# A change to a kernel

A Trainium2 kernel in Tile for eight cores. Each change is traced through the code before it is run; then its result is given, and at the end why.

## The inputs

From the reference program:

~~~python
kernel_name = 'mk_decoder_postln_d1_seqx_r8_25c900'
~~~

The reference program's inputs, by name, type and shape, before any split over the cores:

~~~text
x: bfloat16 [8, 256, 256]
ctx_512: bfloat16 [8, 64, 64]
L0_attn_Wq: bfloat16 [256, 256]
L0_attn_bq: bfloat16 [256]
L0_attn_Wk: bfloat16 [256, 256]
L0_attn_bk: bfloat16 [256]
L0_attn_Wv: bfloat16 [256, 256]
L0_attn_bv: bfloat16 [256]
L0_attn_Wo: bfloat16 [256, 256]
L0_attn_bo: bfloat16 [256]
L0_attn_latent_keys: bfloat16 [64, 256]
L0_xattn_Wq: bfloat16 [2048, 256]
L0_xattn_w_kc_q: bfloat16 [16, 128, 192]
L0_xattn_w_kc_kv: bfloat16 [16, 128, 64]
L0_xattn_W_qr: bfloat16 [16, 192, 64]
L0_xattn_W_kr: bfloat16 [16, 64, 64]
L0_xattn_Wo: bfloat16 [256, 2048]
L0_ffn_w1: bfloat16 [1024, 256]
L0_ffn_g1: bfloat16 [256]
L0_ffn_w2: bfloat16 [1024, 256]
L0_ffn_g2: bfloat16 [256]
L0_ffn_w3: bfloat16 [256, 1024]
L0_ffn_g3: bfloat16 [1024]
~~~

## The kernel

This version passes the check below.

~~~python
import math
import numpy as np
import concourse.bass as bass
import concourse.tile as tile
from concourse import mybir
BF = mybir.dt.bfloat16
F32 = mybir.dt.float32
A = mybir.AluOpType
AF = mybir.ActivationFunctionType
X = mybir.AxisListType.X
ALL = ("core_a", "core_b", "hbm")
FP16 = mybir.dt.float16
OFF = 1536.0
ATH = 0.5 * math.log(3.0)
ORDER = """
*6 Q Q Q Q S0 W S0 W S1 S0 W S0 W K C S0 S0 *3 W S1 S0 S1 S0 S0 *3 L S1 S1 *2 L S1 A0 L A0 S1 L S1 S1 L A0 L A1 A0 A1
*4 K A0 F A1 F K K A1 K K A1 F F
X0 X0 X0 X0 K K X0 K K X1 X0 X1 X0 X1 X1 X0 X1 F X1 X0 X1 X0 *4 X1 X1 silu
H0 X1 *3 H0 *3 H0 H1 H0 H1 H0 H1 H0 H1 H0 H1 H1 H1
"""
def input_shard_spec():
    return {
        "x": (ALL, None, None),
        "ctx_512": (ALL, None, None),
        "L0_xattn_Wq": (ALL, None),
        "L0_xattn_w_kc_q": (ALL, None, None),
        "L0_xattn_w_kc_kv": (ALL, None, None),
        "L0_xattn_W_qr": (ALL, None, None),
        "L0_xattn_W_kr": (ALL, None, None),
        "L0_xattn_Wo": (None, ALL),
        "L0_ffn_w1": (ALL, None),
        "L0_ffn_w2": (ALL, None),
        "L0_ffn_w3": (None, ALL),
    }
def _consts():
    p = np.arange(128)
    ident = np.eye(128)
    bdm = 0.25 * (p[:, None] // 16 == np.arange(8)[None, :])
    hh = p // 64
    h16 = np.arange(16)[None, :]
    same = p[:, None] % 16 == h16
    selx = -1.0 * (same & (p[:, None] < 32))
    selt = -0.5 * (same & (p[:, None] >= 32) & (p[:, None] < 64))
    seln = -1.0 * (same & ((p[:, None] < 16) | ((p[:, None] >= 32) & (p[:, None] < 48))))
    sd = np.stack([(h16 == (2 * j + hh)[:, None]) for j in range(8)], 1).reshape(128, 128)
    return np.concatenate([ident, bdm, selx, selt, seln, sd], 1).astype(np.float32)
def _rope():
    inv = 1.0 / 10000.0 ** (np.arange(0, 64, 2, dtype=np.float32) / np.float32(64))
    f = np.arange(64, dtype=np.float32)[:, None] * inv[None, :]
    sin = np.repeat(np.sin(f), 2, axis=-1)
    cos = np.repeat(np.cos(f), 2, axis=-1)
    sin[:, :32] *= -1.0
    return np.concatenate([cos, sin], 1).astype(np.float32)
def kernel(tc, ins, outs):
    nc = tc.nc
    V, S, G, T, SY = nc.vector, nc.scalar, nc.gpsimd, nc.tensor, nc.sync
    import ml_dtypes
    cdat = nc.inline_tensor(_consts().astype(ml_dtypes.bfloat16), name="cst")
    rdat = nc.inline_tensor(_rope(), name="ropet")
    groups = [list(range(8))]
    with (
        tc.sbuf_pool(name="sb", bufs=1) as sb,
        tc.sbuf_pool(name="wk", bufs=2) as wk,
        tc.psum_pool(name="ps", bufs=3) as ps,
    ):
        heat = [0]
        def bank(tag, dt=F32):
            w = 512 if dt == F32 else 1024
            b = ps.tile([128, w], dt, tag="bank_" + tag, name="bank_" + tag, bufs=2 if tag == "w" else 3)
            for _ in range(heat[0]):
                T.matmul(b[:].bitcast(F32), warm[:, 0:128], warm[:], start=True, stop=True)
            heat[0] = 0
            return b
        TG = ("a", "b")
        S.preload_act_table_set("natural_log_exp_and_others")
        def load(eng, name, shape, src, dt=BF):
            t = sb.tile(shape, dt, name=name)
            eng.dma_start(out=t[:], in_=src)
            return t
        cst = load(SY, "cst_sb", [128, 312], cdat[:, :])
        xs = load(S, "xs", [128, 2, 256], ins["x"][0].rearrange("(t p) d -> p t d", p=128))
        wq = load(SY, "wq", [128, 2, 256], ins["L0_attn_Wq"].rearrange("(t p) d -> p t d", p=128))
        lat = load(S, "lat", [64, 256], ins["L0_attn_latent_keys"][:, :])
        bqv = sb.tile([128, 2, 2], BF, name="bqv")
        SY.dma_start(out=bqv[:, 0, :], in_=ins["L0_attn_bq"].rearrange("(t p) -> p t", p=128))
        xwq = load(G, "xwq", [128, 2, 256], ins["L0_xattn_Wq"].rearrange("(h k) d -> k h d", h=2))
        wkq = load(G, "wkq", [128, 2, 192], ins["L0_xattn_w_kc_q"].rearrange("h k q -> k h q"))
        wkr = load(S, "wkr", [64, 2, 64], ins["L0_xattn_W_kr"].rearrange("h c r -> c h r"))
        wqr = load(S, "wqr", [96, 4, 64], ins["L0_xattn_W_qr"].rearrange("h (c q) r -> q (h c) r", c=2))
        xwo = load(SY, "xwo", [128, 2, 256], ins["L0_xattn_Wo"].rearrange("(t p) k -> p t k", p=128))
        wkv = load(G, "wkv", [128, 2, 64], ins["L0_xattn_w_kc_kv"].rearrange("h k c -> k h c"))
        wo = load(SY, "wo", [128, 2, 256], ins["L0_attn_Wo"].rearrange("(t p) d -> p t d", p=128))
        kv = load(SY, "kv", [64, 64], ins["ctx_512"][0])
        rope = load(SY, "rope", [64, 128], rdat[:, :], F32)
        wv = load(SY, "wv", [128, 2, 256], ins["L0_attn_Wv"].rearrange("(t p) d -> p t d", p=128))
        wn = sb.tile([128, 3, 256], BF, name="wn")
        SY.dma_start(out=wn[:, 0, :], in_=ins["L0_ffn_w1"][:, :])
        SY.dma_start(out=wn[:, 1, :], in_=ins["L0_ffn_w2"][:, :])
        SY.dma_start(
            out=wn[:, 2, :].rearrange("p (t h) -> p t h", t=2),
            in_=ins["L0_ffn_w3"].rearrange("(t p) h -> p t h", p=128),
        )
        SY.dma_start(out=bqv[:, 1, :], in_=ins["L0_attn_bv"].rearrange("(t p) -> p t", p=128))
        bo = load(SY, "bo", [128, 256], ins["L0_attn_bo"][:].partition_broadcast(128))
        g12 = sb.tile([128, 2, 256], BF, name="g12")
        SY.dma_start(out=g12[:, 0, :], in_=ins["L0_ffn_g1"][:].partition_broadcast(128))
        SY.dma_start(out=g12[:, 1, :], in_=ins["L0_ffn_g2"][:].partition_broadcast(128))
        g3 = load(SY, "g3", [128, 1024], ins["L0_ffn_g3"][:].partition_broadcast(128))
        ident = cst[:, 0:128]
        bdm = cst[:, 128:136]
        m_x = cst[:, 136:152]
        m_t = cst[:, 152:168]
        m_n = cst[:, 168:184]
        m_sd = cst[:, 184:312].rearrange("p (j h) -> p j h", j=8)
        def const(shape, val, dt=F32, name="k", eng=None):
            t = sb.tile(shape, dt, name=name)
            (eng or G).memset(t[:], val)
            return t
        def bc(ap, n):
            return ap.unsqueeze(2).to_broadcast([ap.shape[0], ap.shape[1], n])
        warm = const([128, 512], 0.0, BF, name="warm", eng=V)
        ones_f = const([128, 128], 1.0, name="ones_f", eng=V)
        asr = const([128, 4], 0.0, name="asr", eng=V)
        eps5 = const([128, 1], 1e-5, name="eps5", eng=V)
        off = const([128, 1], OFF, name="off", eng=V)
        noff = const([128, 1], -OFF, name="noff", eng=V)
        wkrT = const([128, 128], 0.0, BF, name="wkrT", eng=V)
        KB = const([128, 128], 0.0, BF, name="KB", eng=V)
        sts = [const([128, 128], 0.0, BF, name=f"st{i}", eng=V) for i in range(4)]
        lds = [const([128, 128], 0.0, BF, name=f"lds{i}", eng=V) for i in range(2)]
        mhalf = const([128, 1], -0.5, name="mhalf")
        selx = sb.tile([128, 16, 64], BF, name="selx")
        selt = sb.tile([128, 16, 64], BF, name="selt")
        seln = sb.tile([128, 16, 64], BF, name="seln")
        seld = sb.tile([128, 8, 8, 16], BF, name="seld")
        id16 = sb.tile([128, 128], FP16, name="id16")
        gma = sb.tile([128, 8, 512], BF, name="gma")
        asa = sb.tile([1, 8, 4], F32, name="asa")
        twa = sb.tile([128, 8, 768], BF, name="twa")
        oa = sb.tile([128, 2, 8, 256], BF, name="oa")
        def evac(eng, dst, src):
            (eng.copy if eng is S else eng.tensor_copy)(dst, src)
        def tr(dst, src, n=128):
            T.transpose(dst, src, ident[0:n, 0:n])
        def tr4(src, tag, eng, name):
            dst = sb.tile([128, 2, 256], BF, name=name)
            b = bank(tag, BF)
            for t in range(2):
                for c in range(2):
                    tr(b[:, c * 256 + t * 128:c * 256 + t * 128 + 128], src[:, t, c * 128:(c + 1) * 128])
            evac(eng, dst[:].rearrange("p c n -> p (c n)"), b[:, 0:512])
            return dst
        st_ = {}
        BD = sb.tile([128, 2, 8, 64], BF, name="BD")
        bqf = sb.tile([128, 2], F32, name="bqf")
        QT = sb.tile([128, 2, 256], BF, name="QT")
        sT = sb.tile([128, 2, 128], BF, name="sT")
        gm = sb.tile([128, 2, 256], BF, name="gm")
        a1 = sb.tile([96, 4, 256], BF, name="a1")
        a2 = sb.tile([128, 256], BF, name="a2")
        xwoT = sb.tile([128, 2, 256], BF, name="xwoT")
        asum = sb.tile([128, 3], F32, name="asum")
        wT = sb.tile([128, 3, 256], BF, name="wT")
        wvo = sb.tile([128, 2, 256], BF, name="wvo")
        LW = sb.tile([128, 8, 256], BF, name="LW")
        PT = sb.tile([128, 8, 256], BF, name="PT")
        x1h = sb.tile([128, 2, 256], BF, name="x1h")
        x1l = sb.tile([128, 2, 256], BF, name="x1l")
        x1T = sb.tile([128, 2, 256], BF, name="x1T")
        kr = sb.tile([64, 2, 64], BF, name="kr")
        k1 = sb.tile([64, 64], F32, name="k1")
        k2 = sb.tile([64, 64], F32, name="k2")
        GK = sb.tile([128, 2, 1024], BF, name="GK")
        VM = sb.tile([128, 8, 256], BF, name="VM")
        sm = sb.tile([128, 4], F32, name="sm")
        sw = sb.tile([128, 3], F32, name="sw")
        th = sb.tile([128, 3], F32, name="th")
        nth = sb.tile([128, 3], F32, name="nth")
        la = sb.tile([128, 2, 3], F32, name="la")
        alp = sb.tile([128, 3], F32, name="alp")
        tw = sb.tile([128, 3, 256], BF, name="tw")
        x2 = sb.tile([128, 2, 256], F32, name="x2")
        xqT = sb.tile([128, 2, 2, 256], BF, name="xqT")
        xo = sb.tile([128, 2, 256], BF, name="xo")
        def send(i, dst, src):
            recv = cc.sems[i]
            inc = cc.remote_dma_broadcast_einops(dst, src, remote_sem=recv, repeat="R p f -> S p R f")
            cc.wait_inc(recv, inc, acquire=[dst])
        def gen_q():
            st_["xT"] = tr4(xs, "a", V, "xT")
            V.tensor_copy(bqf[:], bqv[:, 0, :])
            yield
            wqT = tr4(wq, "b", S, "wqT")
            yield
            b = bank("w", BF)
            for g in range(2):
                tr(b[:, g * 64:g * 64 + 64], lat[:, g * 128:(g + 1) * 128], 64)
            for g in range(2):
                V.tensor_tensor(
                    BD[:, g], b[:, g * 64:g * 64 + 64].unsqueeze(1).to_broadcast([128, 8, 64]), bc(bdm, 64), A.mult
                )
            yield
            for g in range(2):
                b = bank("a")
                for c in range(2):
                    T.matmul(b[:, 0:256], wqT[:, c, g * 128:(g + 1) * 128], st_["xT"][:, c, :],
                             start=(c == 0), stop=(c == 1))
                if g == 0:
                    S.activation(QT[:, g, :], b[:, 0:256], AF.Identity, bias=bqf[:, g:g + 1])
                else:
                    V.tensor_scalar(QT[:, g, :], b[:, 0:256], bqf[:, g:g + 1], None, A.add)
            yield
        def gen_s(t):
            v8 = wk.tile([128, 16, 8], F32, name="v8")
            bb = []
            for g in range(2):
                b = bank(TG[t])
                bb.append(b)
                T.matmul(b[:], QT[:, g, t * 128:(t + 1) * 128],
                         BD[:, g].rearrange("p h l -> p (h l)"), start=True, stop=True)
            yield
            for g in range(2):
                for u in range(2):
                    for h in range(4 * u, 4 * u + 4):
                        V.max(out=v8[:, g * 8 + h, :], in_=bb[g][:, h * 64:(h + 1) * 64])
                    yield
            d4 = wk.tile([128, 16, 4], F32, name="d4")
            V.tensor_tensor(d4[:], v8[:, :, 0:4], v8[:, :, 0:1].to_broadcast([128, 16, 4]), A.subtract)
            cm = wk.tile([128, 2, 16], F32, name="cm")
            V.tensor_tensor(cm[:, 1, :], v8[:, :, 3], v8[:, :, 4], A.add)
            e4 = wk.tile([128, 16, 4], F32, name="e4")
            S.activation(e4[:], d4[:], AF.Exp)
            yield
            s4 = wk.tile([128, 16], F32, name="s4")
            V.tensor_reduce(s4[:], e4[:], axis=X, op=A.add)
            l4 = wk.tile([128, 16], F32, name="l4")
            S.activation(l4[:], s4[:], AF.Ln)
            yield
            V.tensor_tensor(cm[:, 0, :], v8[:, :, 0], l4[:], A.add)
            st4 = sts[t][:, 0:64].rearrange("p (a b h) -> p a b h", a=2, b=2)
            V.tensor_copy(st4[:, :, 0, :], cm[:])
            V.tensor_tensor(st4[:, :, 1, :], cm[:], st4[:, :, 0, :], A.subtract)
            yield
            b = bank(TG[t], BF)
            tr(b[:, 0:128], sts[t][:])
            S.copy(sT[:, t, :], b[:, 0:128])
            yield
        def gen_w():
            for h in range(2):
                b = bank("w")
                for c in range(2):
                    T.matmul(b[0:96, c * 256:(c + 1) * 256], wkq[:, h, c * 96:(c + 1) * 96], xwq[:, h, :],
                             start=True, stop=True)
                S.copy(a1[:, 2 * h:2 * h + 2, :].rearrange("p c n -> p (c n)"), b[0:96, :])
                yield
            b = bank("b", BF)
            tr(b[:, 0:64], wkr[:].rearrange("c h r -> c (h r)"), 64)
            for h in range(2):
                hs = slice(h * 64, (h + 1) * 64)
                S.copy(wkrT[hs, h * 64:(h + 1) * 64], b[hs, 0:64])
            yield
            b = bank("w", BF)
            for h in range(2):
                for t in range(2):
                    tr(b[:, h * 256 + t * 128:h * 256 + t * 128 + 128], xwo[:, t, h * 128:(h + 1) * 128])
            S.copy(xwoT[:].rearrange("p c n -> p (c n)"), b[:, 0:512])
            yield
            b = bank("w")
            for h in range(2):
                hs = slice(h * 64, (h + 1) * 64)
                for c in range(2):
                    T.matmul(b[hs, 0:256], wqr[:, 2 * h + c, :], a1[:, 2 * h + c, :], start=(c == 0), stop=(c == 1))
            S.copy(a2[:], b[:, 0:256])
            b = bank("w")
            for h in range(2):
                T.matmul(b[h * 64:(h + 1) * 64, 256:512], wkv[:, h, :], xwoT[:, h, :], start=True, stop=True)
            T.matmul(b[:, 0:256], wkrT[:], a2[:], start=True, stop=True)
            S.copy(gm[:].rearrange("p a n -> p (a n)"), b[:])
            send(0, gma[:], gm[:].rearrange("p a n -> p (a n)"))
            yield
        def gen_f():
            V.tensor_reduce(asum[:], wn[:], axis=X, op=A.add, apply_absolute_value=True)
            b = bank("w")
            T.matmul(b[:, 0:3], ones_f[:], asum[:], start=True, stop=True)
            V.tensor_copy(asr[:, 0:3], b[:, 0:3])
            send(1, asa[:], asr[0:1, :])
            yield
            b = bank("w", BF)
            for i in range(2):
                for c in range(2):
                    tr(b[:, (i * 2 + c) * 128:(i * 2 + c + 1) * 128], wn[:, i, c * 128:(c + 1) * 128])
            for c in range(2):
                tr(b[:, (4 + c) * 128:(5 + c) * 128], wn[:, 2, c * 128:(c + 1) * 128])
            V.tensor_copy(wT[:].rearrange("p c n -> p (c n)"), b[:, 0:768])
            yield
            b = bank("w")
            T.matmul(b[:, 0:32], ones_f[0:1, :], asa[:].rearrange("p r f -> p (r f)"), start=True, stop=True)
            V.tensor_reduce(sm[:], b[:, 0:32].rearrange("p (r f) -> p f r", r=8), axis=X, op=A.add)
            G.tensor_scalar(sw[:], sm[:, 0:3], 1.0 / (1024 * 256), None, A.mult)
            G.tensor_scalar(th[:], sw[:], 1e-8, ATH, A.add, A.mult)
            G.tensor_scalar(nth[:], th[:], -1.0, None, A.mult)
            yield
            for i in range(3):
                lt = wk.tile([128, 256], BF, name="lt")
                V.tensor_scalar(lt[:], wT[:, i, :], nth[:, i:i + 1], None, A.is_lt)
                V.scalar_tensor_tensor(tw[:, i, :], wT[:, i, :], th[:, i:i + 1], lt[:], A.is_gt, A.subtract)
            send(2, twa[:], tw[:].rearrange("p a n -> p (a n)"))
            yield
            S.activation(la[:, 0, :], sw[:], AF.Ln, bias=1.0)
            S.activation(la[:, 1, :], sw[:], AF.Ln, bias=1.0, scale=-1.0)
            G.tensor_tensor(alp[:], la[:, 0, :], la[:, 1, :], A.subtract)
            G.tensor_scalar(alp[:], alp[:], 0.5 / 127.0, None, A.mult)
            yield
        def gen_l():
            woT = st_["woT"] = tr4(wo, "w", S, "woT")
            yield
            b = bank("w")
            for c in range(2):
                for i in range(2):
                    T.matmul(b[:, c * 256:(c + 1) * 256], wv[:, i, c * 128:(c + 1) * 128], woT[:, i, :],
                             start=(i == 0), stop=(i == 1))
            S.copy(wvo[:].rearrange("p c n -> p (c n)"), b[:])
            yield
            for jj in range(4):
                b = bank("w")
                for k in range(2):
                    j = jj * 2 + k
                    T.matmul(b[:, k * 256:(k + 1) * 256],
                             BD[:, j // 4, (j % 4) * 2:(j % 4) * 2 + 2, :].rearrange("p h l -> p (h l)"),
                             woT[:, j // 4, :], start=True, stop=True)
                dst = LW[:, jj * 2:jj * 2 + 2, :].rearrange("p j n -> p (j n)")
                if jj % 2:
                    V.tensor_scalar(dst, b[:], 4.0, None, A.mult)
                else:
                    S.mul(dst, b[:], 4.0)
                yield
        def gen_a(t):
            tk = slice(t * 128, (t + 1) * 128)
            y = None
            for q in range(2):
                be = bank(TG[t])
                bt = bank(TG[t])
                for bb, sel in ((be, selx), (bt, selt)):
                    for k in range(4):
                        j = q * 4 + k
                        lh = BD[:, q, 2 * k:2 * k + 2, :].rearrange("p h l -> p (h l)")
                        T.matmul(bb[:, k * 128:(k + 1) * 128], lh, QT[:, q, tk], start=True, stop=False)
                        T.matmul(bb[:, k * 128:(k + 1) * 128],
                                 sel[:, 2 * j:2 * j + 2, :].rearrange("p h l -> p (h l)"),
                                 sT[:, t, :], start=False, stop=True)
                ex = wk.tile([128, 4, 128], BF, name="ex")
                S.activation(ex[:].rearrange("p a b -> p (a b)"), be[:], AF.Exp)
                V.scalar_tensor_tensor(
                    PT[:, q * 4:q * 4 + 4, tk], bt[:].rearrange("p (a b) -> p a b", a=4), 0.0,
                    ex[:], A.is_ge, A.mult)
                yield
            y = bank(TG[t])
            o = y[:, 0:256]
            T.matmul(o, ident, bo[:], start=True, stop=False)
            for i in range(2):
                T.matmul(o, bqv[:, 1, i:i + 1].to_broadcast([128, 128]), st_["woT"][:, i, :], start=False, stop=False)
            T.matmul(o, ident, xs[:, t, :], start=False, stop=False)
            for c in range(2):
                T.matmul(o, st_["xT"][:, c, tk], wvo[:, c, :], start=False, stop=False)
            for j in range(4):
                T.matmul(o, PT[:, j, tk], LW[:, j, :], start=False, stop=False)
            yield
            for j in range(4, 8):
                T.matmul(o, PT[:, j, tk], LW[:, j, :], start=False, stop=(j == 7))
            mv = bn(o)
            ln = wk.tile([128, 1], F32, name="ln")
            S.activation(ln[:], mv[:, 1:2], AF.Ln, bias=eps5[:])
            rs = wk.tile([128, 1], F32, name="rs1")
            S.activation(rs[:], ln[:], AF.Exp, scale=-0.5)
            V.tensor_scalar(x1h[:, t, :], o, mv[:, 0:1], rs[:], A.subtract, A.mult)
            yield
            b = bank(TG[t], BF)
            for c in range(2):
                tr(b[:, c * 128:c * 128 + 128], x1h[:, t, c * 128:(c + 1) * 128])
            S.copy(x1T[:, :, tk], b[:, 0:256].rearrange("p (c n) -> p c n", c=2))
            nm = affine(mv, rs, "nm1")
            xf = wk.tile([128, 256], F32, name="xf")
            S.activation(xf[:], o, AF.Identity, bias=nm[:], scale=rs[:])
            G.tensor_tensor(x1l[:, t, :], xf[:], x1h[:, t, :], A.subtract)
            yield
        def bn(src):
            st6 = wk.tile([128, 6], F32, name="st6")
            V.bn_stats(st6[:], src)
            mv = wk.tile([128, 2], F32, name="mv")
            V.bn_aggr(mv[:], st6[:])
            return mv
        def rsqrt(name, var, mul, add):
            ve = wk.tile([128, 1], F32, name=name + "v")
            G.tensor_scalar(ve[:], var, mul, add, A.mult, A.add)
            rs = wk.tile([128, 1], F32, name=name)
            G.tensor_tensor(rs[:], ve[:], mhalf[:], A.pow)
            return rs
        def affine(mv, rs, name):
            nm = wk.tile([128, 1], F32, name=name)
            G.tensor_scalar(nm[:], mv[:, 0:1], rs[:], -1.0, A.mult, A.mult)
            return nm
        def gen_k():
            G.tensor_tensor(k1[:], kv[:], rope[:, 0:64], A.mult)
            G.tensor_tensor(k2[:, 0:32], kv[:, 32:64], rope[:, 64:96], A.mult)
            G.tensor_tensor(k2[:, 32:64], kv[:, 0:32], rope[:, 96:128], A.mult)
            G.tensor_tensor(kr[:], k1[:].unsqueeze(1).to_broadcast([64, 2, 64]),
                            k2[:].unsqueeze(1).to_broadcast([64, 2, 64]), A.add)
            yield
            b = bank("w", BF)
            tr(b[:, 0:64], kr[:].rearrange("l h c -> l (h c)"), 64)
            for h in range(2):
                hs = slice(h * 64, (h + 1) * 64)
                S.copy(KB[hs, h * 64:(h + 1) * 64], b[hs, 0:64])
            yield
            for q in range(2):
                for c in range(2):
                    b = bank("w")
                    for k in range(4):
                        j = q * 4 + k
                        T.matmul(b[:, k * 128:(k + 1) * 128], gma[:, j, c * 128:(c + 1) * 128], KB[:],
                                 start=True, stop=True)
                    evac(V if c else S, GK[:, c, q * 512:(q + 1) * 512], b[:])
                    yield
            for jj in range(4):
                b = bank("w")
                T.matmul(b[:], KB[:], gma[:, 2 * jj:2 * jj + 2, 256:512], start=True, stop=True)
                S.copy(VM[:, 2 * jj:2 * jj + 2, :].rearrange("p j n -> p (j n)"), b[:])
                yield
        def gen_x(t):
            tk = slice(t * 128, (t + 1) * 128)
            st = sts[2 + t]
            bs = []
            for q in range(2):
                b = bank(TG[t])
                for c in range(2):
                    T.matmul(b[:], x1T[:, c, tk], GK[:, c, q * 512:(q + 1) * 512], start=(c == 0), stop=(c == 1))
                V.tensor_reduce(st[:, q * 8:q * 8 + 8], b[:].rearrange("p (h l) -> p h l", h=8), axis=X, op=A.max)
            yield
            b = bank(TG[t], BF)
            mT = wk.tile([128, 128], BF, name="mT")
            E = wk.tile([128, 8, 128], BF, name="E")
            for q in range(2):
                bs.append(bank(TG[t]))
                for k in range(4):
                    j = q * 4 + k
                    for c in range(2):
                        T.matmul(bs[q][:, k * 128:(k + 1) * 128], GK[:, c, j * 128:(j + 1) * 128], x1T[:, c, tk],
                                 start=(c == 0 and k == 0), stop=False, skip_group_check=True)
                yield
            tr(b[:, 0:128], st[:])
            S.copy(mT[:], b[:, 0:128])
            yield
            for q in range(2):
                for k in range(4):
                    j = q * 4 + k
                    T.matmul(bs[q][:, k * 128:(k + 1) * 128],
                             selx[:, 2 * j:2 * j + 2, :].rearrange("p h l -> p (h l)"), mT[:],
                             start=False, stop=True, skip_group_check=True)
                S.activation(E[:, q * 4:q * 4 + 4, :].rearrange("p a b -> p (a b)"), bs[q][:], AF.Exp)
            yield
            b = bank(TG[t])
            for j in range(8):
                T.matmul(b[:, 0:128], seld[:, j].rearrange("p a h -> p (a h)"), E[:, j, :],
                         start=(j == 0), stop=(j == 7))
            ld = wk.tile([128, 128], F32, name="ld")
            S.activation(ld[:], b[:, 0:128], AF.Ln)
            V.tensor_copy(lds[t][0:64, :], ld[0:64, :])
            V.tensor_tensor(lds[t][32:64, :], ld[32:64, :], lds[t][32:64, :], A.subtract)
            yield
            P2 = wk.tile([128, 8, 128], BF, name="P2")
            for q in range(2):
                for k in range(4):
                    j = q * 4 + k
                    T.matmul(bs[q][:, k * 128:(k + 1) * 128],
                             seln[:, 2 * j:2 * j + 2, :].rearrange("p h l -> p (h l)"), lds[t][:],
                             start=False, stop=True, skip_group_check=True)
                S.activation(P2[:, q * 4:q * 4 + 4, :].rearrange("p a b -> p (a b)"), bs[q][:], AF.Exp)
            yield
            b = bank(TG[t])
            y = b[:, 0:256]
            T.matmul(y, ident, x1h[:, t, :], start=True, stop=False)
            T.matmul(y, ident, x1l[:, t, :], start=False, stop=False)
            for j in range(8):
                T.matmul(y, P2[:, j, :], VM[:, j, :], start=False, stop=(j == 7))
            mv = bn(y)
            rr = rsqrt("rr", mv[:, 1:2], 1.0 + 1e-8, 1e-13)
            xg = wk.tile([128, 2, 256], F32, name="xg")
            for i in range(2):
                V.scalar_tensor_tensor(xg[:, i, :], y, mv[:, 0:1], g12[:, i, :], A.subtract, A.mult)
            mx = wk.tile([128, 2], F32, name="mx")
            V.tensor_reduce(mx[:], xg[:], axis=X, op=A.max, apply_absolute_value=True)
            rs = rsqrt("rs2", mv[:, 1:2], 1.0, 1e-5)
            nm = affine(mv, rs, "nm2")
            yield
            cl = wk.tile([128, 2], F32, name="cl")
            V.tensor_scalar(cl[:], mx[:], rr[:], 1e-4, A.mult, A.max)
            rc = wk.tile([128, 2], F32, name="rc")
            V.reciprocal(rc[:], cl[:])
            cs = wk.tile([128, 2], F32, name="cs")
            V.tensor_scalar(cs[:], rc[:], rr[:], 127.0, A.mult, A.mult)
            dd = wk.tile([128, 2], F32, name="dd")
            G.tensor_tensor(dd[:], cl[:], alp[:, 0:2], A.mult)
            z = wk.tile([128, 2, 256], FP16, name="z")
            zc = wk.tile([128, 2, 256], FP16, name="zc")
            for i in range(2):
                V.tensor_scalar(z[:, i, :], xg[:, i, :], cs[:, i:i + 1], OFF, A.mult, A.add)
            V.tensor_scalar(zc[:], z[:], OFF - 128.0, OFF + 127.0, A.max, A.min)
            S.activation(x2[:, t, :], y, AF.Identity, bias=nm[:], scale=rs[:])
            st_["dd", t] = dd
            yield
            b = bank(TG[t], FP16)
            for i in range(2):
                for c in range(2):
                    T.transpose(b[:, (i * 2 + c) * 128:(i * 2 + c + 1) * 128], zc[:, i, c * 128:(c + 1) * 128], id16[:])
            for i in range(2):
                (V.tensor_scalar(xqT[:, i, :, tk], b[:, i * 256:(i + 1) * 256].rearrange("p (c n) -> p c n", c=2),
                                 -OFF, None, A.add) if i == 0 else
                 S.activation(xqT[:, i, :, tk], b[:, i * 256:(i + 1) * 256].rearrange("p (c n) -> p c n", c=2),
                              AF.Identity, bias=noff[:]))
            yield
        def gen_ff(t):
            tk = slice(t * 128, (t + 1) * 128)
            dd = st_["dd", t]
            h = wk.tile([128, 1024], F32, name="h")
            ss = wk.tile([128, 2], F32, name="ss")
            hg = wk.tile([128, 1024], F32, name="hg")
            mxh = wk.tile([128, 2], F32, name="mxh")
            for q in range(2):
                hs = slice(q * 512, (q + 1) * 512)
                p = (bank(TG[t]), bank("w"))
                for i in range(2):
                    for c in range(2):
                        T.matmul(p[i][:], xqT[:, i, c, tk],
                                 twa[:, q * 4:q * 4 + 4, i * 256 + c * 128:i * 256 + c * 128 + 128],
                                 start=(c == 0), stop=(c == 1))
                a = wk.tile([128, 512], F32, name="a")
                S.activation(a[:], p[0][:], AF.Silu, scale=dd[:, 0:1])
                V.scalar_tensor_tensor(h[:, hs], a[:], dd[:, 1:2], p[1][:], A.mult, A.mult)
                yield
                sq = wk.tile([128, 512], BF, name="sq")
                S.activation(sq[:], h[:, hs], AF.Square, accum_out=ss[:, q:q + 1])
                (V if q else G).tensor_tensor(hg[:, hs], h[:, hs], g3[:, hs], A.mult)
            for q in range(2):
                V.tensor_reduce(mxh[:, q:q + 1], hg[:, q * 512:(q + 1) * 512], axis=X, op=A.max,
                                apply_absolute_value=True)
            mh = wk.tile([128, 1], F32, name="mh")
            V.tensor_tensor(mh[:], mxh[:, 0:1], mxh[:, 1:2], A.max)
            s1 = wk.tile([128, 1], F32, name="s1")
            G.tensor_tensor(s1[:], ss[:, 0:1], ss[:, 1:2], A.add)
            r = rsqrt("r2", s1[:], 1.0 / 1024, 1e-8)
            yield
            cl = wk.tile([128, 1], F32, name="cl2")
            V.tensor_scalar(cl[:], mh[:], r[:], 1e-4, A.mult, A.max)
            rc = wk.tile([128, 1], F32, name="rc2")
            V.reciprocal(rc[:], cl[:])
            cs = wk.tile([128, 1], F32, name="cs2")
            V.tensor_scalar(cs[:], rc[:], r[:], 127.0, A.mult, A.mult)
            d3 = wk.tile([128, 1], F32, name="d3")
            G.tensor_tensor(d3[:], cl[:], alp[:, 2:3], A.mult)
            z = wk.tile([128, 1024], FP16, name="z2")
            zc = wk.tile([128, 1024], FP16, name="zc2")
            S.activation(z[:, 0:512], hg[:, 0:512], AF.Identity, bias=off[:], scale=cs[:])
            V.tensor_scalar(z[:, 512:1024], hg[:, 512:1024], cs[:], OFF, A.mult, A.add)
            for q in (1, 0):
                V.tensor_scalar(zc[:, q * 512:(q + 1) * 512], z[:, q * 512:(q + 1) * 512],
                                OFF - 128.0, OFF + 127.0, A.max, A.min)
            yield
            hqT = wk.tile([128, 8, 128], BF, name="hqT")
            for q in (1, 0):
                b = bank(TG[t], FP16)
                for k in range(4):
                    T.transpose(b[:, k * 128:(k + 1) * 128], zc[:, (q * 4 + k) * 128:(q * 4 + k + 1) * 128], id16[:])
                dst = hqT[:, q * 4:q * 4 + 4, :].rearrange("p a b -> p (a b)")
                if q:
                    V.tensor_scalar(dst, b[:, 0:512], -OFF, None, A.add)
                else:
                    S.activation(dst, b[:, 0:512], AF.Identity, bias=noff[:])
            yield
            b = bank(TG[t])
            o = b[:, 0:256]
            for n, k in enumerate((4, 5, 6, 7, 0, 1, 2, 3)):
                T.matmul(o, hqT[:, k, :], twa[:, k, 512:768], start=(n == 0), stop=(n == 7))
            y = wk.tile([128, 256], F32, name="y")
            V.scalar_tensor_tensor(y[:], o, d3[:], x2[:, t, :], A.mult, A.add)
            mv = bn(y[:])
            rs = rsqrt("rs3", mv[:, 1:2], 1.0, 1e-5)
            yield
            V.tensor_scalar(xo[:, t, :], y[:], mv[:, 0:1], rs[:], A.subtract, A.mult)
            send(3 + t, oa[:, t], xo[:, t, :])
            SY.dma_start(out=ov[t], in_=oa[:, t])
            yield
        ov = outs[0][:, :, :].rearrange("b (t p) d -> t p b d", p=128)
        gens = {}
        mk = {"Q": gen_q, "W": gen_w, "F": gen_f, "L": gen_l, "K": gen_k}
        for t in "01":
            mk["S" + t] = lambda t=int(t): gen_s(t)
            mk["A" + t] = lambda t=int(t): gen_a(t)
            mk["X" + t] = lambda t=int(t): gen_x(t)
            mk["H" + t] = lambda t=int(t): gen_ff(t)
        with tc.collective(
            replica_groups=groups, shared_outs=[gma[:], asa[:], twa[:], oa[:, 0], oa[:, 1]], sems=5
        ) as cc:
            G.tensor_copy(selx[:], bc(m_x, 64))
            G.tensor_copy(selt[:], bc(m_t, 64))
            with tc.manual_schedule(engines={mybir.EngineType.PE, mybir.EngineType.Activation,
                                             mybir.EngineType.DVE, mybir.EngineType.Pool}):
                for tok in ORDER.split():
                    if tok == "C":
                        G.tensor_copy(seln[:], bc(m_n, 64))
                        G.tensor_copy(seld[:], m_sd.unsqueeze(2).to_broadcast([128, 8, 8, 16]))
                        G.tensor_copy(id16[:], ident)
                    elif tok[0] == "*":
                        heat[0] = int(tok[1:])
                    elif tok == "silu":
                        S.preload_act_table_set("silu_and_others")
                    else:
                        if tok not in gens:
                            gens[tok] = mk[tok]()
                        next(gens[tok])
~~~

## The check

Each version is built for the chip and then run in the instruction-level simulator with its race detector on. The run must end, and the outputs must be finite and agree with the reference within bounds. A version can fail by a data race, a semaphore race, a deadlock, NaN or inf, wrong values, a read of memory that it has not written, or a refusal by the build. The simulator fills memory that was never written with NaN and refuses most reads of bytes that still belong to an earlier tile. Tile gives a tile its slot at its first write; tiles of one tag take their slots in the order in which the code first writes them, while other ready work may be reordered; a deadlock over slots is found when the kernel is built.

## Change 1, to the kernel above

~~~diff
--- before.py
+++ after.py
@@ -13,10 +13,10 @@
 OFF = 1536.0
 ATH = 0.5 * math.log(3.0)
 ORDER = """
-*6 Q Q Q Q S0 W S0 W S1 S0 W S0 W K C S0 S0 *3 W S1 S0 S1 S0 S0 *3 L S1 S1 *2 L S1 A0 L A0 S1 L S1 S1 L A0 L A1 A0 A1
-*4 K A0 F A1 F K K A1 K K A1 F F
-X0 X0 X0 X0 K K X0 K K X1 X0 X1 X0 X1 X1 X0 X1 F X1 X0 X1 X0 *4 X1 X1 silu
-H0 X1 *3 H0 *3 H0 H1 H0 H1 H0 H1 H0 H1 H0 H1 H1 H1
+*6 Q Q Q Q S0 W S0 W S1 S0 W S0 W K C K S0 S0 W L S1 S0 W S1 S0 L S0 L S1 S1 S1 L F A0 L S1 A0 S1 L S1 A0 A1 A0 A1 F
+K K A0 A1 K K A1 K K K K A1
+X0 X0 X0 F F X0 X1 X0 X1 X0 X1 X1 X0 X1 F X1 X0 X1 X0 X1 X1 silu
+H0 X1 H0 H0 H1 H0 H1 H0 H1 H0 H1 H0 H1 H1 H1
 """
 def input_shard_spec():
     return {
@@ -271,6 +271,7 @@
                 for c in range(2):
                     T.matmul(b[hs, 0:256], wqr[:, 2 * h + c, :], a1[:, 2 * h + c, :], start=(c == 0), stop=(c == 1))
             S.copy(a2[:], b[:, 0:256])
+            yield
             b = bank("w")
             for h in range(2):
                 T.matmul(b[h * 64:(h + 1) * 64, 256:512], wkv[:, h, :], xwoT[:, h, :], start=True, stop=True)
~~~

### Trace

1. Hunks, in order.
 - `ORDER` is rewritten: all "*3" and "*4" heat tokens go and "*6" stays. K, W, L, F, A, X and H steps move. This touches the order of writes into the tags `bank_a`, `bank_b`, `bank_w`, the sends 0 to 2, and how often each generator is advanced.
 - In `gen_w` a `yield` is inserted after `S.copy(a2[:], b[:, 0:256])`, before the next `bank("w")`. No shape or index changes.

2. The new yield. `gen_w` now has yields at: the h loop (2), wkrT, xwoT, a2, send, so 6. The W tokens are four up to "W K C K", then "S0 S0 W" and "S1 S0 W", so 6. The bank holding a2's product is read by `S.copy(a2[:], ...)` before the pause, so no `bank_w` slot is held over it with a reader still to come. `send(0, gma[:], ...)` is in the sixth W, in line 1. The first reader of gma is the third K, in line 2. This hunk closes.

3. Are the other generators still run to their ends?
 - `gen_q`: 4 yields, 4 Q.
 - `gen_s`: 1+4+4 = 9. S0 appears 9 times. S1 appears at 1, 2, 3, then three in a row, then 7, 8, 9. Equal.
 - `gen_l`: 2+4 = 6, L appears 6 times.
 - `gen_a`: 2+3 = 5. A0 has 4 in line 1 and 1 in line 2; A1 has 2 and 3. Equal.
 - `gen_k`: 2+4+4 = 10. K has 2 in line 1 and 2+2+4 in line 2. Equal.
 - `gen_f`: 5. F has 2 in line 1, "F F", and one more. Equal.
 - `gen_ff`: 2+5 = 7. H0 and H1 each appear 7 times.

4. `gen_x`: yields after the row maxima (1), in the second q loop (2, 3), after mT (4), E (5), lds (6), P2 (7), nm2 (8), `st_["dd", t] = dd` (9), xqT (10). X0 in the new line 3: "X0 X0 X0" 3, after "F F" 4, then 5, 6, after "X1 X1" 7, after "F X1" 8, after "X1" 9, then "X1 X1 silu". Line 4 holds no X0. That is 9, against 10 yields. The old line had "X0 X0 X0 X0", then one after "K K", then five: 10. X1 is 9 in line 3 plus one in line 4, so 10.

5. What does the missing tenth X0 leave undone? The ninth call stops at the yield after `st_["dd", t] = dd`. The code after it transposes `zc` and writes `xqT[:, i, :, tk]`, with tk = 0:128 for t = 0. It never runs. Is there another writer of those columns? Only `gen_x(1)` writes xqT elsewhere, with tk = 128:256. Nothing else names xqT as an output, and it gets no memset.

6. The reader. H0's first step runs `T.matmul(p[i][:], xqT[:, i, c, tk], ...)` with tk = 0:128, for q = 0, i and c in 0..1. `dd = st_["dd", t]` exists, so Python does not stop. In line 4 "H0 X1" puts this first H0 ahead of the tenth X1, so even the t = 1 half of the tile is unwritten when H0 is traced: the tile has had no write at all. H0's second step reads the same columns again. No ordering repairs this, since the bytes have no producer. This is a read of memory never written, certain on every schedule.

7. Remaining places, briefly.
 - alp: the fifth F precedes the ninth X0 (`dd`), and also the ninth X1. Closed.
 - VM: K's tenth step is in line 2, before X0's eighth. GK is complete before X0's first. Closed.
 - sT: S0's ninth comes before the first A0, S1's ninth before the first A1. Closed.
 - LW: the sixth L precedes the third A0, which reads LW[0..3]; wvo is in the second L. Closed.
 - selx, selt: written before the schedule. seln, seld and id16 are written at C, ahead of every X. Closed.
 - Banks: in X0 the tag `bank_a` holds the mT bank and two `bs` banks, 3 of 3. The next `bank(TG[t])` follows `S.copy(mT[:], ...)`, which frees one, and A0 ended in line 2. Closed.
 - Fewer heat matmuls only remove accesses to fresh banks that later `start=True` matmuls or transposes overwrite.

8. The forecast rests on step 6: `xqT[:, :, :, 0:128]` has no writer, and TensorE takes it as the stationary operand of the first feed-forward matmul. NaN in an output would follow only if that read were let through. The unwritten read comes first, whether the build or the simulator reports it.

Verdict before the run: it reads memory that it has not written, or goes out of bounds (chance of passing: 2 in 100).

### Result

The version read memory that it had not written, or went out of bounds.

~~~text
concourse.bass_interp.WorkerFailure: Worker process crashed during simulation: 3 (exit code 1), 6 (exit code 1)
Worker 3 raised RuntimeError: Attempt to read data for sbuf tensor xqT_214 (id: 78) accessed memory that's uninitialized
(The other workers' errors are in this exception's `raised`, and on stderr.)
~~~

## Trying a fix

Steps 4 to 6 found this fault: `xqT_214`, which worker 3 calls uninitialized, is the `xqT` of the feed-forward matmuls. The new `X0 X0 X0 F F` line set it off. `ORDER` needs a tenth `X0` before the first `H0`; the opening run had four originally.

~~~diff
--- before.py
+++ after.py
@@ -16,5 +16,5 @@
 *6 Q Q Q Q S0 W S0 W S1 S0 W S0 W K C K S0 S0 W L S1 S0 W S1 S0 L S0 L S1 S1 S1 L F A0 L S1 A0 S1 L S1 A0 A1 A0 A1 F
 K K A0 A1 K K A1 K K K K A1
-X0 X0 X0 F F X0 X1 X0 X1 X0 X1 X1 X0 X1 F X1 X0 X1 X0 X1 X1 silu
+X0 X0 X0 X0 F F X0 X1 X0 X1 X0 X1 X1 X0 X1 F X1 X0 X1 X0 X1 X1 silu
 H0 X1 H0 H0 H1 H0 H1 H0 H1 H0 H1 H0 H1 H1 H1
 """
~~~

X0 now advances ten times, so the `xqT` columns 0:128 are written before the first H0 reads them. The fifth F still precedes X0's ninth step, which reads `alp`, and both A generators have ended before X0 takes its `bank_a` slots. No tag gains a tile beyond the passing kernel's total. The remaining risk is a fault in the rewritten order that the crash hid; the counts of the other generators make that unlikely. Chance of passing: 94 in 100.

The patched version passed the check.

The run confirms that one more `X0` in line 3 of `ORDER` is enough; the patched version was not run on a chip. The patch cures the fault, since the missing step now runs. It gives up no part of the change. The token could also stand elsewhere in line 3, because the write need only come before the first H0. No run tested the `yield` in `gen_w` or any reordered line alone.

## Why change 1 failed

Bytes that a matmul multiplies need a writer before that read: the check lists a read of memory not written among the faults, and the code shows that one generator step is the only writer of these columns. A generator that is left unfinished raises nothing in Python. A chip would be harmed too, because TensorE would use whatever lies in those SBUF bytes (not run). In the first kernel ten X0 tokens protected the same lines.

The trace in hindsight. Steps 4 to 6 decided it, and they hold. The recounts of the other generators hold too: W 6, L 6, K 10, F 5, S0 and S1 9, A0 and A1 5, X1 10, H0 and H1 7. One phrase of step 1 is false: the H steps do not move, since line 4 only loses its two "*3" tokens and keeps the order of its H and X1 tokens. Its list of removed heat tokens also leaves out the "*2" of line 1. The forecast rests on neither.

The doubt about what reports the read is settled: the build accepted the kernel and the simulation stopped. The added yield and the other tokens stand unchanged in the patched version, and only X0's steps from the fourth on fall one X0 token earlier, so its pass agrees with the closings of step 7.

To carry over. When a hand-written order of generator steps is edited, count the tokens of each generator against its yields, and for a missing last step name the buffer only that step writes and its first reader.
